# A change to a kernel

A Trainium2 kernel in raw Bass. Each change is traced through the code before it is run; then its result is given, and at the end why.

## The inputs

From the reference program:

~~~python
kernel_name = 'mk_decoder_preln_d4_seqx_r8_1f1ff6'
~~~

The reference program's inputs, by name, type and shape:

~~~text
x: float32 [8, 256, 128]
ctx_1024: float32 [8, 512, 128]
mask_BxSxS2_ik1: int32 [8, 256, 512]
mask_SxS2_ik0: int32 [256, 512]
L0_attn_wq: float32 [128, 1024]
L0_attn_wk_down: float32 [128, 64]
L0_attn_wv_down: float32 [128, 64]
L0_attn_wk_up: float32 [32, 128]
L0_attn_wv_up: float32 [32, 128]
L0_attn_wo: float32 [1024, 128]
L0_xattn_w_q: float32 [128, 128]
L0_xattn_w_k: float32 [128, 128]
L0_xattn_w_v: float32 [128, 128]
L0_xattn_w_o: float32 [128, 128]
L0_ffn_gate_w: float32 [16, 128]
L0_ffn_w1: float32 [16, 128, 512]
L0_ffn_w2: float32 [16, 512, 128]
L1_attn_Wq: float32 [8, 128, 16]
L1_attn_bq: float32 [8, 16]
L1_attn_Wk: float32 [8, 128, 16]
L1_attn_bk: float32 [8, 16]
L1_attn_Wv: float32 [8, 128, 16]
L1_attn_bv: float32 [8, 16]
L1_attn_Wc2q: float32 [8, 16, 8]
L1_attn_bc2q: float32 [8, 8]
L1_attn_Wo: float32 [128, 128]
L1_attn_bo: float32 [128]
L1_attn_g1: float32 [128]
L1_attn_beta1: float32 [128]
L1_attn_g2: float32 [128]
L1_attn_beta2: float32 [128]
L1_attn_W1: float32 [128, 512]
L1_attn_b1: float32 [512]
L1_attn_Wm: float32 [512, 8]
L1_attn_bm: float32 [8]
L1_attn_Wqo: float32 [8, 512]
L1_attn_bqo: float32 [512]
L1_attn_W2: float32 [512, 128]
L1_attn_b2: float32 [128]
L1_xattn_Wq: float32 [128, 128]
L1_xattn_bq: float32 [128]
L1_xattn_Wk: float32 [128, 128]
L1_xattn_bk: float32 [128]
L1_xattn_Wv: float32 [128, 128]
L1_xattn_bv: float32 [128]
L1_xattn_Wo: float32 [128, 128]
L1_xattn_bo: float32 [128]
L1_ffn_gate_query: float32 [16, 128]
L1_ffn_log_temp: float32 []
L1_ffn_w1: float32 [16, 128, 512]
L1_ffn_b1: float32 [16, 512]
L1_ffn_w2: float32 [16, 512, 128]
L1_ffn_b2: float32 [16, 128]
L2_attn_Wq: float32 [128, 1024]
L2_attn_Wkv: float32 [128, 512]
L2_attn_Wo: float32 [1024, 128]
L2_attn_bo: float32 [128]
L2_xattn_Wq: float32 [128, 128]
L2_xattn_bq: float32 [128]
L2_xattn_Wk: float32 [128, 128]
L2_xattn_bk: float32 [128]
L2_xattn_Wv: float32 [128, 128]
L2_xattn_bv: float32 [128]
L2_ffn_gate_w: float32 [8, 128]
L2_ffn_expert_gate: float32 [8, 352, 128]
L2_ffn_expert_up: float32 [8, 352, 128]
L2_ffn_expert_down: float32 [8, 128, 352]
L2_ffn_shared_gate: float32 [352, 128]
L2_ffn_shared_up: float32 [352, 128]
L2_ffn_shared_down: float32 [128, 352]
L3_attn_Wa: float32 [3072, 128]
L3_attn_Wout_w: float32 [128, 1024]
L3_attn_Wout_b: float32 [128]
L3_xattn_Wq: float32 [128, 128]
L3_xattn_bq: float32 [128]
L3_xattn_Wk: float32 [128, 128]
L3_xattn_bk: float32 [128]
L3_xattn_Wv: float32 [128, 128]
L3_xattn_bv: float32 [128]
L3_xattn_Wo: float32 [128, 128]
L3_xattn_bo: float32 [128]
L3_ffn_router_w: float32 [32, 128]
L3_ffn_router_b: float32 [32]
L3_ffn_weights1: float32 [32, 128, 32]
L3_ffn_bias1: float32 [32, 32]
L3_ffn_weights2: float32 [32, 32, 128]
L3_ffn_bias2: float32 [32, 128]
~~~

## The kernel

This version passes the check below. Parts that the changes do not touch are left out, as marked.

~~~python
import concourse.bass as bass
from concourse import mybir
from concourse.alu_op_type import AluOpType as ALU
from contextlib import ExitStack
import struct
import numpy as np
F32 = mybir.dt.float32
BF16 = mybir.dt.bfloat16
I32 = mybir.dt.int32
U32 = mybir.dt.uint32
ACT = mybir.ActivationFunctionType
AX = mybir.AxisListType.X
P = 128
B = 8
S = 256
# ... lines 16 to 26 left out
BANK = 512
# ... lines 28 to 33 left out
        self.sem, self.per_pass = sem, per_pass
# ... lines 35 to 63 left out
class Ahead:
    def __init__(self, nc, ctx, name, kept, w):
        self.kept, self.used, self.w, self.tiles, self.loads, self.own = kept, 0, w, {}, [], True
        self.sem = ctx.enter_context(nc.semaphore(name + "_weights_ahead"))
# ... lines 68 to 78 left out
    def load(self, eng):
        for dst, source in self.loads:
            eng.dma_start(dst, source).then_inc(self.sem, 16)
# ... lines 82 to 131 left out
def attention(nc, x_sb, const, w, cfg, ahead):
# ... lines 133 to 156 left out
    with ExitStack() as ctx:
        sb = lambda n, s, d=F32: ctx.enter_context(nc.sbuf_tensor(cfg["name"] + n, s, d))
        ps = lambda n, s, d=F32: ctx.enter_context(nc.psum_tensor(cfg["name"] + n, s, d))
        sem = Semaphores(nc, ctx, cfg["name"])
# ... lines 161 to 255 left out
        stage = [0 if n < early else later.get(it[0], 1) for n, it in enumerate(items)]
        full = [sem.step(f"full_{st}_", max(1, stage.count(st))) for st in range(5)]
        took = {(who, st): sem.step(f"{who}_took_{st}_", max(1, sum(i[2] == who and stage[n] == st for n, i in enumerate(items))))
                for who in ("act", "dve") for st in range(5)}
        def item(kind, which=0):
            return [n for n, i in enumerate(items) if i[0] == kind][which]
# ... lines 262 to 305 left out
        def order_by_parts():
            front = [("ln", 0), ("ln_rest", 0)]
            for n, it in enumerate(items):
# ... lines 309 to 330 left out
            for i, (kind, k) in enumerate(rear):
# ... lines 332 to 335 left out
                both += [(f[0], f[1], 1) for j, f in enumerate(front) if min(j * places // len(front), len(rear) - 1) == i]
            return both
        def order_by_slots():
# ... lines 339 to 347 left out
            first = {a: n for n, (kind, a, who) in enumerate(items) if kind == "s"}
# ... lines 349 to 357 left out
        both = order_by_slots() if small else order_by_parts()
# ... lines 359 to 361 left out
        bank_of, before = {}, {}
        for pos, (n, off) in enumerate(order):
# ... lines 364 to 406 left out
        with nc.Block() as block:
# ... lines 408 to 495 left out
            def _(dve):
                def masks_and_ready():
                    dve.wait_ge(ready, n_ready)
                    ahead.loaded(dve)
                    if masked and not mask_each:
                        dve.wait_ge(mask_loaded, 32)
                        for m, made_of in enumerate((mask_q[:], mask_k[:, 0])):
# ... lines 503 to 505 left out
                def step(kind, k, b, par):
# ... lines 507 to 515 left out
                    if kind == "ln_rest":
# ... lines 517 to 521 left out
                        if mask_each:
                            wait_step(dve, masks_in, b, 16)
                            two_back(dve, t_full, b)
                            for m, dst in enumerate((mask_q[:], mask_k[:, par])):
                                dve.tensor_scalar(dst.rearrange("p a b -> p (a b)"), mask_in[:, m, :], 1.0, MASKED_FINITE,
# ... lines 527 to 726 left out
            def _(pe):
                def step(kind, k, b, par):
# ... lines 729 to 854 left out
                    if kind in ("values", "values_first", "values_second"):
# ... lines 856 to 867 left out
                        for i, (col, t, q0, nq) in enumerate(pieces):
# ... lines 869 to 882 left out
                        if not small:
                            for i, (col, t, q0, nq) in enumerate(pieces):
# ... lines 885 to 915 left out
def attention_rows(nc, x_sb, const, w, cfg, ahead, follow):
    C, kd = cfg["chunks"], cfg["kd"]
    R = P // kd
# ... lines 919 to 926 left out
    P_RING, T_RING, SUM_RING = 2 * R, 3 * R, 4
# ... lines 928 to 962 left out
    number = {o: n for n, o in enumerate(items)}
# ... lines 964 to 972 left out
    with ExitStack() as ctx:
        sb = lambda n, s, d=F32: ctx.enter_context(nc.sbuf_tensor(name + n, s, d))
        ps = lambda n, s, d=F32: ctx.enter_context(nc.psum_tensor(name + n, s, d))
        sem = Semaphores(nc, ctx, name)
# ... lines 977 to 997 left out
        top = sb("top", [P, SUM_RING, R, QT])
# ... lines 999 to 1021 left out
        rotation_count = {o: n + 1 for n, o in enumerate(rotations)}
# ... lines 1023 to 1030 left out
        def projected(eng, o):
# ... lines 1032 to 1034 left out
            if kind == "q":
                dst = qT[:, par, k * 2:k * 2 + 2, :].rearrange("p c s -> p (c s)")
            elif kind == "k":
                dst = kT[:, par, k * 2:k * 2 + 2, :].rearrange("p c s -> p (c s)")
            elif vcols >= BANK:
                t, c0 = divmod(k * BANK, vcols)
                dst = v[:, par, t, c0:c0 + BANK]
            else:
                dst = v[:, par].rearrange("p t c -> p (t c)")
            return dst, bank[:, 0:dst.shape[1]], took[consumer[kind]]
# ... lines 1045 to 1049 left out
        with nc.Block() as block:
# ... lines 1051 to 1059 left out
            def _(pool):
                if out_bias:
                    ahead.loaded(pool)
                for o in order:
# ... lines 1064 to 1080 left out
                    if rope and kind in ("q", "k"):
                        r = rotation_count[o] - 1
                        pool.wait_ge(swap_done, r + 1)
                        dst = (qT if kind == "q" else kT)[:, b % 2, 2 * k:2 * k + 2, :]
                        pool.tensor_tensor(dst.rearrange("p c s -> p (c s)"), tilted[:, r % 2, 0, :], swapped[:, r % 2, :],
                                           ALU.add).then_inc(rotated, 1)
            @block.vector
            def _(dve):
                if rope:
                    ahead.loaded(dve)
                for o in order:
# ... lines 1092 to 1124 left out
                    elif kind in ("q", "k", "v") and consumer[kind] == "dve":
                        dst, src, took_it = projected(dve, o)
                        dve.tensor_copy(dst, src).then_inc(took_it, 1)
                    if kind == "max":
                        for n, c, j, slot in heads_of(b, k):
                            bank = ps_s[:, n % s_banks, :]
                            dve.wait_ge(s_full, n + 1)
                            if causal:
                                for t in range(QT):
                                    span = bank[:, S * t:S * t + keys_of(t)]
                                    last = dve.tensor_tensor_reduce(span, span, const["causal_min"][:, S - keys_of(t):S], 1.0, -2 * MASKED,
                                                                    ALU.add, ALU.min, accum_out=top[:, slot, j, t:t + 1])
                                last.then_inc(top_done, 1)
                            else:
                                dve.tensor_reduce(top[:, slot, j, :], bank.rearrange("p (t k) -> p t k", t=QT), AX,
# ... lines 1140 to 1161 left out
            def _(act):
                for o in order:
# ... lines 1164 to 1171 left out
                    if kind in ("q", "k", "v") and consumer[kind] == "act":
                        dst, src, took_it = projected(act, o)
                        act.activation(dst, src, ACT.Copy, scale=cfg["q_scale"] if kind == "q" else 1.0).then_inc(took_it, 1)
                    if kind == "exp":
                        for n, c, j, slot in heads_of(b, k):
# ... lines 1177 to 1179 left out
                            for t in range(QT):
                                last = act.activation(probs[:, n % P_RING, t, 0:keys_of(t)], ps_s[:, n % s_banks, S * t:S * t + keys_of(t)],
                                                      ACT.Exp, scale=-1.0, bias=top[:, slot, j, t:t + 1],
# ... lines 1183 to 1197 left out
            def _(pe):
                ahead.loaded(pe)
                for o in order:
# ... lines 1201 to 1269 left out
                    if kind == "values":
# ... lines 1271 to 1276 left out
                        for i, (col, kt, q0, nq) in enumerate(pieces):
# ... lines 1278 to 1291 left out
def attention_masked(nc, x_sb, const, w, name, ahead):
# ... lines 1293 to 1314 left out
    number = {o: n for n, o in enumerate(items)}
# ... lines 1316 to 1319 left out
    with ExitStack() as ctx:
        sb = lambda n, s, d=F32: ctx.enter_context(nc.sbuf_tensor(name + n, s, d))
        ps = lambda n, s, d=F32: ctx.enter_context(nc.psum_tensor(name + n, s, d))
        sem = Semaphores(nc, ctx, name)
# ... lines 1324 to 1332 left out
        top, sums, inverse = sb("top", [P, 2, QT]), sb("sums", [P, 2, QT]), sb("inverse", [P, 2, QT])
# ... lines 1334 to 1353 left out
        with nc.Block() as block:
# ... lines 1355 to 1379 left out
            def _(dve):
                for o in order:
# ... lines 1382 to 1408 left out
                    if kind == "max":
# ... lines 1410 to 1415 left out
                        dve.tensor_reduce(top[:, par, k:k + 1], bank, AX, ALU.min).then_inc(top_done, 1)
# ... lines 1417 to 1425 left out
            def _(act):
                for o in order:
# ... lines 1428 to 1444 left out
                    if kind == "exp":
# ... lines 1446 to 1448 left out
                        act.activation(probs[:, u % 3, :], ps_s[:, u % 4, :], ACT.Exp, scale=-1.0, bias=top[:, par, k:k + 1],
# ... lines 1450 to 1511 left out
def normalize_all(nc, x_sb, xn, xT, const, name, to_dram=(), stored=None, loads=()):
    with ExitStack() as ctx:
        sb = lambda n, s, d=F32: ctx.enter_context(nc.sbuf_tensor(name + n, s, d))
        sem = Semaphores(nc, ctx, name)
# ... lines 1516 to 1522 left out
        with nc.Block() as block:
# ... lines 1524 to 1552 left out
            def _(sp):
                for dst, s, landed in loads:
                    sp.dma_start(dst, s).then_inc(landed, 16)
                for what, dst in to_dram:
# ... lines 1557 to 1559 left out
                    sp.dma_start(dst.rearrange("(t p) d -> p t d", p=P), s[:]).then_inc(stored, 16)
        sem.clear()
def ffn_argmax_experts(nc, x_sb, const, w, cfg):
# ... lines 1563 to 1570 left out
    with ExitStack() as ctx:
        sb = lambda n, s, d=F32: ctx.enter_context(nc.sbuf_tensor(cfg["name"] + n, s, d))
        sem = Semaphores(nc, ctx, cfg["name"])
# ... lines 1574 to 1605 left out
        with nc.Block() as block:
            @block.sync
            def _(sp):
                sp.dma_start(w_r[:], w["w_r"]).then_inc(router_in, 16)
                sp.dma_start(b_r[:], w["b_r"].broadcast_to([P, E])).then_inc(router_in, 16)
                for dst, s in loads:
                    sp.dma_start(dst, s).then_inc(loaded, 16)
# ... lines 1613 to 1626 left out
            def _(dve):
                n_stat = 0
                for n in range(NT // LN_PART):
# ... lines 1630 to 1632 left out
                    for i, t in enumerate(part):
# ... lines 1634 to 1774 left out
def ffn_routed_experts(nc, x_sb, const, w, cfg, follow):
# ... lines 1776 to 1787 left out
    with ExitStack() as ctx:
        sb = lambda n, s, d=F32: ctx.enter_context(nc.sbuf_tensor(cfg["name"] + n, s, d))
        sem = Semaphores(nc, ctx, cfg["name"])
# ... lines 1791 to 1802 left out
        top = sb("top", [P, 4, NT])
# ... lines 1804 to 1843 left out
        with nc.Block() as block:
# ... lines 1845 to 1901 left out
            def _(dve):
                n_stat = 0
                for n in range(NT // LN_PART):
# ... lines 1905 to 1907 left out
                    for i, t in enumerate(part):
# ... lines 1909 to 1931 left out
                chain(dve.tensor_reduce(top[:, 0], lg, AX, ALU.max))
                chain(dve.tensor_tensor(logits[:], lg, spread(top[:, 0]), ALU.subtract))
                dve.wait_ge(exped, 1)
                chain(dve.tensor_reduce(top[:, 1], prob[:], AX, ALU.add))
                chain(dve.reciprocal(top[:, 1], top[:, 1]))
                chain(dve.tensor_tensor(prob[:], prob[:], spread(top[:, 1]), ALU.mult))
                for k in range(TOP):
                    chain(dve.tensor_reduce(top[:, 2 + k], prob[:], AX, ALU.max))
                    chain(dve.tensor_tensor(hot[:, k], prob[:], spread(top[:, 2 + k]), ALU.is_equal))
                    chain(dve.tensor_tensor(hot[:, k], hot[:, k], down, ALU.mult))
                    chain(dve.tensor_reduce(top[:, 0], hot[:, k], AX, ALU.max))
                    chain(dve.tensor_tensor(hot[:, k], hot[:, k], spread(top[:, 0]), ALU.is_equal))
# ... lines 1944 to 1978 left out
                chain(dve.tensor_tensor(top[:, 0], top[:, 2], top[:, 3], ALU.add))
                chain(dve.tensor_scalar(top[:, 0], top[:, 0], 1e-20, None, ALU.add))
                chain(dve.reciprocal(top[:, 0], top[:, 0]))
                for k in range(TOP):
                    chain(dve.tensor_tensor(top[:, 2 + k], top[:, 2 + k], top[:, 0], ALU.mult))
                def products(n):
                    for i, (c0, rows) in enumerate(parts):
# ... lines 1986 to 2019 left out
                for n in range(NT // PART):
                    dve.wait_ge(gathered[n], 16 * TOP)
                    for k in range(TOP):
                        if k >= 1:
                            dve.wait_ge(x_done, PART * (TOP * n + k))
                        for t in range(n * PART, (n + 1) * PART):
                            dve.scalar_tensor_tensor(x_sb[:, t, :], back[:, k, t, :], top[:, 2 + k, t:t + 1], x_sb[:, t, :], ALU.mult,
                                                     ALU.add).then_inc(x_done, 1)
            @block.scalar
            def _(act):
# ... lines 2030 to 2037 left out
                def gates(n):
                    for i, (c0, rows) in enumerate(parts):
# ... lines 2040 to 2057 left out
            def _(pe):
# ... lines 2059 to 2084 left out
                def hidden(n):
# ... lines 2086 to 2093 left out
                    for i, (c0, rows) in enumerate(parts):
# ... lines 2095 to 2100 left out
                def down(n):
# ... lines 2102 to 2105 left out
                    for a in range(2):
                        for i, (c0, rows) in enumerate(parts):
# ... lines 2108 to 2134 left out
def ffn_capacity_experts(nc, x_sb, const, w, cfg, follow):
    E, HID = 16, 512
    CAP = int(1.25 * NT * P / E)
# ... lines 2138 to 2142 left out
    with ExitStack() as ctx:
        sb = lambda n, s, d=F32: ctx.enter_context(nc.sbuf_tensor(cfg["name"] + n, s, d))
        sem = Semaphores(nc, ctx, cfg["name"])
# ... lines 2146 to 2187 left out
        with nc.Block() as block:
# ... lines 2189 to 2228 left out
            def _(dve):
# ... lines 2230 to 2239 left out
                for n in range(NT // LN_PART):
# ... lines 2241 to 2243 left out
                    for i, t in enumerate(part):
# ... lines 2245 to 2356 left out
                        keep_clock(pe, const, ps[:, 2, :], 100)
                    pe.wait_ge(slots_in[e // PART], 16)
                    if e >= 2:
                        pe.wait_ge(rows_out, e - 1)
                    for a in range(2):
                        last = pe.transpose(t_bank(e)[:, a * HALF:(a + 1) * HALF], slots[:, 2 * e + a, 0:P], const["ident"][0:HALF, 0:HALF])
                    last.then_inc(rows_turned, 1)
                def hidden(e):
                    pe.wait_ge(w_in[e // PART], 32 * PART)
                    pe.wait_ge(rows_out, e + 1)
                    for k in range(2):
                        if e >= 2:
                            pe.wait_ge(h_out, 2 * (e - 2) + k + 1)
                        for c in (2 * k, 2 * k + 1):
                            last = pe.matmul(h_bank(e, k)[:, (c % 2) * CAP:(c % 2 + 1) * CAP], w_1[:, e, c * P:(c + 1) * P],
                                             slotsT[:, e % 2, :], start=True, stop=True)
                        last.then_inc(h_full, 1)
                def back_to_model(e):
                    pe.wait_ge(h_out, 2 * e + 2)
                    if e >= 2:
                        pe.wait_ge(y_out, e - 1)
                    for a in range(2):
                        for c in range(HC):
                            last = pe.matmul(y_bank(e)[:, a * P:(a + 1) * P], hT[:, e % 2, c, a * HALF:(a + 1) * HALF], w_2[:, e, c, :],
                                             start=(c == 0), stop=(c == HC - 1))
                    last.then_inc(y_full, 1)
                turn(0)
                turn(1)
                hidden(0)
                for e in range(E):
                    if e + 2 < E:
                        turn(e + 2)
                    if e + 1 < E:
                        hidden(e + 1)
                    back_to_model(e)
        sem.clear()
def ffn_choosing_experts(nc, x_sb, const, w, cfg, follow):
    E, HID, CAP, ROUNDS = 16, 512, int(S * 2.0 / 16), 6
    W_RING, Y_RING, PART = 4, 4, 4
    HC = HID // P
    BQ = P // CAP
    J = B // BQ
    ROWS = J * P
    with ExitStack() as ctx:
        sb = lambda n, s, d=F32: ctx.enter_context(nc.sbuf_tensor(cfg["name"] + n, s, d))
        sem = Semaphores(nc, ctx, cfg["name"])
        xn = sb("xn", [P, NT, P])
        xT = sb("xT", [P, NT * P])
        xn_dram = nc.dram_tensor(cfg["name"] + "xn_dram", (NT * P, P), F32, kind="Internal").ap()
        sum_dram = [nc.dram_tensor(cfg["name"] + n, (NT * P, P), F32, kind="Internal").ap() for n in ("sum_even", "sum_odd")]
        w_r = sb("w_r", [P, E])
        temp = sb("temp", [P, 3])
        loaded, temp_in, stored = sem("loaded"), sem("temp_in"), sem("stored")
        normalize_all(nc, x_sb, xn, xT, const, cfg["name"] + "ln_", [("x", sum_dram[0]), ("xn", xn_dram)], stored,
                      [(w_r[:], w["w_r"], loaded), (temp[:, 0:1], w["log_temp"].broadcast_to([P, 1]), temp_in)])
        w_1 = sb("w_1", [P, W_RING, HID])
        w_2 = sb("w_2", [P, W_RING, HC, P])
        b_1 = sb("b_1", [P, E, HC])
        b_2 = sb("b_2", [1, E, P])
        blank = sb("blank", [P, NT, P])
        odd_sum = sb("odd_sum", [P, NT, P])
        by_token = sb("by_token", [P, QT * B, E])
        lowered = sb("lowered", [P, QT * B, E])
        exps = sb("exps", [P, QT * B, E])
        tok_small = sb("tok_small", [P, 3, QT * B])
        by_pair = sb("by_pair", [P, S])
        pair_exps = sb("pair_exps", [P, S])
        pair_small = sb("pair_small", [P, 4])
        aff = sb("aff", [P, 2, S])
        gates = sb("gates", [P, CAP])
        picks = sb("picks", [P, CAP], U32)
        picks_f = sb("picks_f", [P, 2, CAP])
        gate_col = sb("gate_col", [P, J, E])
        pick_col = sb("pick_col", [P, J, E], U32)
        rows = sb("rows", [P, E * J, P])
        rowsT = sb("rowsT", [P, 2, ROWS])
        hT = sb("hT", [P, 2, HC, ROWS])
        y = sb("y", [P, Y_RING, J, P])
        ps = ctx.enter_context(nc.psum_tensor(cfg["name"] + "ps", [P, 8, BANK], F32))
        start, logit_full = sem("start"), sem("logit_full")
        tok_low, tok_exp, tok_sum, tok_log, tok_new = (sem(n) for n in ("tok_low", "tok_exp", "tok_sum", "tok_log", "tok_new"))
        pair_low, pair_exp, pair_sum, pair_new = (sem(n) for n in ("pair_low", "pair_exp", "pair_sum", "pair_new"))
        to_pair, to_token = sem("to_pair"), sem("to_token")
        top, picked, cols = sem("top"), sem("picked"), sem("cols")
        rows_turned, rows_out = sem("rows_turned"), sem("rows_out")
        gathered = [cfg["pool_dma"](f"L1f_gathered_{n}") for n in range(E // PART)]
        scattered = [cfg["pool_dma"]("L1f_scattered_even"), cfg["pool_dma"]("L1f_scattered_odd")]
        w_in = [sem(f"w_in_{n}_") for n in range(W_RING)]
        biases, blanked, zeroed = sem("biases"), sem("blanked"), sem("zeroed")
        h_full, h_out, y_full, y_out = sem("h_full"), sem("h_out"), sem("y_full"), sem("y_out")
        even_back, odd_back, summed = sem("even_back"), sem("odd_back"), sem("summed")
        t_bank = lambda e: ps[:, 1 + e % 2, 0:ROWS]
        h_bank = lambda e, c: ps[:, 4 + 2 * (e % 2) + c // 2, (c % 2) * ROWS:(c % 2 + 1) * ROWS]
        y_bank = lambda e: ps[:, 3 * (e % 2), :]
        with nc.Block() as block:
            @block.sync
            def _(sp):
                sem.start(sp)
                sp.dma_start(b_1[:], w["b_1"].rearrange("e p c -> p e c")).then_inc(biases, 16)
                sp.dma_start(b_2[:], w["b_2"].rearrange("(a e) d -> a e d", a=1)).then_inc(biases, 16)
                for e in range(E):
                    if e >= W_RING:
                        sp.wait_ge(y_full, e - W_RING + 1)
                    sp.dma_start(w_1[:, e % W_RING, :], w["w_1"][e]).then_inc(w_in[e % W_RING], 16)
                    sp.dma_start(w_2[:, e % W_RING], w["w_2"][e]).then_inc(w_in[e % W_RING], 16)
                    if e == W_RING - 1:
                        sp.wait_ge(blanked, 1)
                        sp.dma_start(sum_dram[1].rearrange("(t p) d -> p t d", p=P), blank[:]).then_inc(zeroed, 16)
                        if follow is not None:
                            follow.load(sp)
                sp.wait_ge(scattered[0], 16 * J * (E // 2))
                sp.dma_start(x_sb[:], sum_dram[0].rearrange("(t p) d -> p t d", p=P)).then_inc(even_back, 16)
                sp.wait_ge(scattered[1], 16 * J * (E // 2))
                sp.dma_start(odd_sum[:], sum_dram[1].rearrange("(t p) d -> p t d", p=P)).then_inc(odd_back, 16)
# ... lines 2471 to 2477 stand in the diff
                        pool.indirect_dma_start(rows[:, e * J + j, :], None, xn_dram,
                                                bass.IndirectOffsetOnAxis(ap=pick_col[:, j, e:e + 1], axis=0)).then_inc(
                                                    gathered[e // PART], 16)
                pool.wait_ge(zeroed, 16)
                for e in range(E):
                    if e >= 2:
                        pool.wait_ge(scattered[e % 2], 16 * J * (e // 2))
                    pool.wait_ge(y_out, e + 1)
                    for j in range(J):
                        pool.indirect_dma_start(sum_dram[e % 2], bass.IndirectOffsetOnAxis(ap=pick_col[:, j, e:e + 1], axis=0),
                                                y[:, e % Y_RING, j, :], None, compute_op=ALU.add).then_inc(scattered[e % 2], 16)
            @block.vector
            def _(dve):
                def spread(a):
                    return a.rearrange("p (t a) -> p t a", a=1).broadcast_to([P, QT * B, E])
                dve.wait_ge(start, 1)
                dve.reciprocal(temp[:, 2:3], temp[:, 1:2]).then_inc(start, 1)
                dve.wait_ge(start, 2)
                dve.wait_ge(logit_full, 1)
                for q in range(QT):
                    dve.tensor_scalar(by_token[:, q * B:(q + 1) * B, :],
                                      ps[:, 0, 0:NT * E].rearrange("p (b q e) -> p q b e", b=B, q=QT)[:, q], temp[:, 2:3],
                                      None, ALU.mult).then_inc(start, 1)
                dve.wait_ge(start, 2 + QT)
                dve.tensor_reduce(tok_small[:, 0], by_token[:], AX, ALU.max).then_inc(tok_low, 1)
                dve.wait_ge(tok_low, 1)
                dve.tensor_tensor(lowered[:], by_token[:], spread(tok_small[:, 0]), ALU.subtract).then_inc(tok_low, 1)
                dve.wait_ge(tok_exp, 1)
                dve.tensor_reduce(tok_small[:, 1], exps[:], AX, ALU.add).then_inc(tok_sum, 1)
                dve.wait_ge(tok_log, 1)
                dve.tensor_tensor(by_token[:], lowered[:], spread(tok_small[:, 2]), ALU.subtract).then_inc(tok_new, 1)
                dve.wait_ge(to_pair, 1)
                dve.tensor_reduce(pair_small[:, 0:1], ps[:, 1, 0:S], AX, ALU.max).then_inc(pair_low, 1)
                dve.wait_ge(pair_low, 1)
                dve.tensor_scalar(pair_small[:, 1:2], pair_small[:, 0:1], -1.0, None, ALU.mult).then_inc(pair_low, 1)
                dve.wait_ge(pair_exp, 1)
                dve.reciprocal(pair_small[:, 3:4], pair_small[:, 2:3]).then_inc(pair_sum, 1)
                dve.wait_ge(pair_sum, 1)
                dve.tensor_scalar(by_pair[:], pair_exps[:], pair_small[:, 3:4], None, ALU.mult).then_inc(pair_new, 1)
                for r in range(1, ROUNDS):
                    token_now = ps[:, 2, 0:S].rearrange("p (t e) -> p t e", e=E)
                    dve.wait_ge(to_token, r)
                    dve.tensor_reduce(tok_small[:, 1], token_now, AX, ALU.add).then_inc(tok_sum, 1)
                    dve.wait_ge(tok_sum, 2 * r)
                    dve.reciprocal(tok_small[:, 2], tok_small[:, 1]).then_inc(tok_sum, 1)
                    dve.wait_ge(tok_sum, 2 * r + 1)
                    dve.tensor_tensor(by_token[:], token_now, spread(tok_small[:, 2]), ALU.mult).then_inc(tok_new, 1)
                    dve.wait_ge(to_pair, r + 1)
                    dve.tensor_reduce(pair_small[:, 2:3], ps[:, 1, 0:S], AX, ALU.add).then_inc(pair_sum, 1)
                    dve.wait_ge(pair_sum, 2 * r)
                    dve.reciprocal(pair_small[:, 3:4], pair_small[:, 2:3]).then_inc(pair_sum, 1)
                    dve.wait_ge(pair_sum, 2 * r + 1)
                    dve.tensor_scalar(by_pair[:] if r + 1 < ROUNDS else aff[:, 0, :], ps[:, 1, 0:S], pair_small[:, 3:4], None,
                                      ALU.mult).then_inc(pair_new, 1)
                dve.wait_ge(pair_new, ROUNDS)
                n = 0
                for k in range(CAP // 8):
                    a, eight = aff[:, k % 2, :], slice(8 * k, 8 * k + 8)
                    dve.max(gates[:, eight], a).then_inc(top, 1)
                    n += 1
                    dve.wait_ge(top, n)
                    dve.max_index(picks[:, eight], gates[:, eight], a).then_inc(top, 1)
                    dve.match_replace(aff[:, 1 - k % 2, :], gates[:, eight], a, -1.0).then_inc(top, 1)
                    n += 2
                    dve.wait_ge(top, n)
                dve.tensor_copy(picks_f[:, 0, :], picks[:]).then_inc(top, 1)
                dve.wait_ge(top, n + 1)
                dve.tensor_scalar(picks_f[:, 1, :], picks_f[:, 0, :], const["first_token"][:, 0:1], None, ALU.add).then_inc(top, 1)
                dve.wait_ge(picked, 1)
                for i, dst in enumerate((pick_col, gate_col)):
                    for q in range(BQ):
                        dve.tensor_copy(dst[CAP * q:CAP * (q + 1)],
                                        ps[0:CAP, 3, i * P:(i + 1) * P].rearrange("c (j q e) -> c q j e", j=J, q=BQ)[:, q]).then_inc(
                                            cols, 1)
                dve.wait_ge(cols, 2 * BQ)
                for e in range(E):
                    dve.wait_ge(y_full, e + 1)
                    if e >= Y_RING:
                        dve.wait_ge(scattered[e % 2], 16 * J * ((e - Y_RING) // 2 + 1))
                    for j in range(J):
                        last = dve.tensor_scalar(y[:, e % Y_RING, j, :], y_bank(e)[:, j * P:(j + 1) * P], gate_col[:, j, e:e + 1],
                                                 None, ALU.mult)
                    last.then_inc(y_out, 1)
                dve.wait_ge(even_back, 16)
                dve.wait_ge(odd_back, 16)
                dve.tensor_tensor(x_sb[:], x_sb[:], odd_sum[:], ALU.add).then_inc(summed, 1)
            @block.scalar
            def _(act):
                act.wait_ge(temp_in, 16)
                act.activation(temp[:, 1:2], temp[:, 0:1], ACT.Exp).then_inc(start, 1)
                act.wait_ge(tok_low, 2)
                act.activation(exps[:], lowered[:], ACT.Exp).then_inc(tok_exp, 1)
                act.wait_ge(tok_sum, 1)
                act.activation(tok_small[:, 2], tok_small[:, 1], ACT.Ln).then_inc(tok_log, 1)
                act.wait_ge(pair_low, 2)
                act.activation(pair_exps[:], ps[:, 1, 0:S], ACT.Exp, bias=pair_small[:, 1:2],
                               accum_out=pair_small[:, 2:3]).then_inc(pair_exp, 1)
                act.wait_ge(biases, 32)
                def turned_copy(e):
                    act.wait_ge(rows_turned, e + 1)
                    if e >= 2:
                        act.wait_ge(h_full, 2 * (e - 1))
                    act.activation(rowsT[:, e % 2, :], t_bank(e), ACT.Copy).then_inc(rows_out, 1)
                turned_copy(0)
                for e in range(E):
                    if e + 1 < E:
                        turned_copy(e + 1)
                    if e >= 2:
                        act.wait_ge(y_full, e - 1)
                    for k in range(2):
                        act.wait_ge(h_full, 2 * e + k + 1)
                        for c in (2 * k, 2 * k + 1):
                            last = act.activation(hT[:, e % 2, c, :], h_bank(e, c), ACT.Gelu_apprx_tanh, bias=b_1[:, e, c:c + 1])
                        last.then_inc(h_out, 1)
            @block.tensor
            def _(pe):
                pe.wait_ge(loaded, 16)
                for t in range(NT):
                    last = pe.matmul(ps[:, 0, t * E:(t + 1) * E], xT[:, t * P:(t + 1) * P], w_r[:], start=True, stop=True)
                last.then_inc(logit_full, 1)
                for r in range(ROUNDS):
                    pe.wait_ge(tok_new, r + 1)
                    for q in range(QT):
                        last = pe.transpose(ps[:, 1, q * P:(q + 1) * P],
                                            by_token[:, q * B:(q + 1) * B, :].rearrange("p b e -> p (b e)"), const["ident"][:])
                    last.then_inc(to_pair, 1)
                    if r + 1 < ROUNDS:
                        pe.wait_ge(pair_new, r + 1)
                        for q in range(QT):
                            last = pe.transpose(ps[:, 2, q * P:(q + 1) * P], by_pair[:, q * P:(q + 1) * P], const["ident"][:])
                        last.then_inc(to_token, 1)
                pe.wait_ge(top, 3 * (CAP // 8) + 2)
                pe.transpose(ps[0:CAP, 3, 0:P], picks_f[:, 1, :], const["ident"][:])
                pe.transpose(ps[0:CAP, 3, P:2 * P], gates[:], const["ident"][:]).then_inc(picked, 1)
                pe.wait_ge(biases, 32)
                def turn(e):
                    if e == 0:
                        keep_clock(pe, const, ps[:, 1, :], 50)
                    pe.wait_ge(gathered[e // PART], 16 * J * PART)
                    if e >= 2:
                        pe.wait_ge(rows_out, e - 1)
                    for j in range(J):
                        last = pe.transpose(t_bank(e)[:, j * P:(j + 1) * P], rows[:, e * J + j, :], const["ident"][:])
                    last.then_inc(rows_turned, 1)
                def hidden(e):
                    pe.wait_ge(w_in[e % W_RING], 32 * (e // W_RING + 1))
                    pe.wait_ge(rows_out, e + 1)
                    for k in range(2):
                        if e >= 2:
                            pe.wait_ge(h_out, 2 * (e - 2) + k + 1)
                        for c in (2 * k, 2 * k + 1):
                            last = pe.matmul(h_bank(e, c), w_1[:, e % W_RING, c * P:(c + 1) * P], rowsT[:, e % 2, :], start=True, stop=True)
                        last.then_inc(h_full, 1)
                def back(e):
                    pe.wait_ge(h_out, 2 * e + 2)
                    if e >= 2:
                        pe.wait_ge(y_out, e - 1)
                    for j in range(J):
                        out = y_bank(e)[:, j * P:(j + 1) * P]
                        for c in range(HC):
                            pe.matmul(out, hT[:, e % 2, c, j * P:(j + 1) * P], w_2[:, e % W_RING, c, :], start=(c == 0), stop=False)
                        last = pe.matmul(out, const["ones"][0:1, :], b_2[:, e, :], start=False, stop=True)
                    last.then_inc(y_full, 1)
                turn(0)
                turn(1)
                hidden(0)
                for e in range(E):
                    if e + 2 < E:
                        turn(e + 2)
                    if e + 1 < E:
                        hidden(e + 1)
                    back(e)
        sem.clear()
def attention_fidelity(nc, x_sb, y_all, const, w, name, tail_loads, tail_loaded, ahead, follow):
    H, HD, NQ = 8, 16, 8
    PAIRS, GROUPS, RING3 = H // 2, 2, 3
    HALF, TILT, SIN_PART, EPS_COS = 0.5, 0.1, 10.0, 1e-8
    SMALL = HALF * TILT
    EDGE = SMALL * (1.0 - 2.0 ** -20)
    QK_SCALE = -HALF * HD ** -0.5
    LN_STEPS = 3 * QT + 1
    G = B * GROUPS
    P_RING, T_RING = 4, 8
    COPIES = ("act", "dve")
    copy_engine = lambda n: COPIES[n % len(COPIES)]
    order = []
    def put(kind, b, k=0):
        if 0 <= b < B:
            order.append((kind, b, k))
    for b in range(-3, B):
        put("cw", b, 0)
        for h in range(H):
            put("sin", b, h)
        put("norms", b + 1)
        put("cw", b, 1)
        put("x", b + 2)
        put("weigh", b, 0)
        put("exp", b, 0)
        put("q", b + 2)
        put("weigh", b, 1)
        put("turn", b, 0)
        put("cw", b, 2)
        put("exp", b, 1)
        put("rows", b + 1)
        put("k", b + 2)
        put("weigh", b, 2)
        put("turn", b, 1)
        put("cw", b, 3)
        put("qc", b + 1)
        put("inverse", b, 0)
        put("exp", b, 2)
        put("c", b + 2)
        put("weigh", b, 3)
        put("turn", b, 2)
        put("dots", b + 1, 0)
        put("values", b, 0)
        put("spread", b, 0)
# ... lines 2695 to 2714 left out
    number = {o: n for n, o in enumerate(items)}
# ... lines 2716 to 2720 left out
    wide_number = {o: n for n, o in enumerate(wides)}
# ... lines 2722 to 2725 left out
    with ExitStack() as ctx:
        sb = lambda n, s, d=F32: ctx.enter_context(nc.sbuf_tensor(name + n, s, d))
        ps = lambda n, s, d=F32: ctx.enter_context(nc.psum_tensor(name + n, s, d))
        sem = Semaphores(nc, ctx, name)
# ... lines 2730 to 2749 left out
        top, sums = sb("top", [P, 2, H, QT]), sb("sums", [P, 2, H, QT])
# ... lines 2751 to 2790 left out
        with nc.Block() as block:
            @block.sync
            def _(sp):
                if ahead.own:
                    ahead.load(sp)
                for dst, s in tail_loads:
                    sp.dma_start(dst, s).then_inc(tail_loaded, 16)
# ... lines 2798 to 2867 left out
            def _(dve):
# ... lines 2869 to 2871 left out
                for o in order:
# ... lines 2873 to 2934 left out
                    if kind == "weigh":
# ... lines 2936 to 2942 left out
                        for a in range(2):
# ... lines 2944 to 2946 left out
                            for t in range(QT):
                                part = work[:, par, h, t * S:(t + 1) * S]
                                last = dve.tensor_tensor_reduce(part, bank[:, t * S:(t + 1) * S], part, 1.0, -2 * MASKED, ALU.add, ALU.min,
                                                                accum_out=top[:, par, h, t:t + 1])
# ... lines 2951 to 2976 left out
            def _(act):
                act.wait_ge(scaled, 2)
                for o in order:
# ... lines 2980 to 2984 left out
                    if kind in ("q", "k"):
# ... lines 2986 to 2988 left out
                        dst, bias, factor = (qT, b_qs, QK_SCALE) if kind == "q" else (kT, b_k, 1.0)
                        for c in range(GROUPS):
                            last = act.activation(dst[:, b % RING3, c, :], ps_m[:, c * S:(c + 1) * S], ACT.Identity, scale=factor,
# ... lines 2992 to 3007 left out
                    if kind == "exp":
                        for h in (2 * k, 2 * k + 1):
# ... lines 3010 to 3013 left out
                            for t in range(QT):
                                last = act.activation(probs[:, n % P_RING, t, :], work[:, par, h, t * S:(t + 1) * S], ACT.Exp, scale=-1.0,
                                                      bias=top[:, par, h, t:t + 1], accum_out=sums[:, par, h, t:t + 1])
# ... lines 3017 to 3031 left out
            def _(pe):
# ... lines 3033 to 3035 left out
                for o in order:
# ... lines 3037 to 3072 left out
                    if kind == "c":
# ... lines 3074 to 3077 left out
                        for a, (src, wts) in enumerate(((qT, w_cs), (kT, w_c))):
# ... lines 3079 to 3087 left out
                    if kind == "qc":
                        pe.wait_ge(hat_done, b + 1)
                        banks = wide_banks(o)
                        for a, src in enumerate((q_hat[:, par], c_tok[:, par, 1])):
# ... lines 3092 to 3152 left out
    sem = Semaphores(nc, ctx, name)
# ... lines 3154 to 3160 left out
def fidelity_tail(nc, x_sb, y_all, const, t, name):
# ... lines 3162 to 3165 left out
    with ExitStack() as ctx:
        sb = lambda n, s: ctx.enter_context(nc.sbuf_tensor(name + n, s, F32))
        ps = lambda n, s: ctx.enter_context(nc.psum_tensor(name + n, s, F32))
        sem = t["semaphores"]
# ... lines 3170 to 3188 left out
        with nc.Block() as block:
# ... lines 3190 to 3196 left out
                pool.wait_ge(t["sem"], LOADED)
# ... lines 3198 to 3213 left out
            def _(dve):
# ... lines 3215 to 3225 left out
                def normalize(dst, src, which, i):
                    dve.wait_ge(powered, which * NB + i + 1)
                    for a in range(i * TB, (i + 1) * TB):
                        dve.tensor_scalar(dst[:, a, :], src[:, a, :], mean_var[:, which, a, 0:1], rstd[:, which, a:a + 1],
# ... lines 3230 to 3277 left out
                act.wait_ge(t["sem"], LOADED)
# ... lines 3279 to 3294 left out
                pe.wait_ge(t["sem"], LOADED)
# ... lines 3296 to 3342 left out
        sem = Semaphores(nc, own, "start_")
# ... lines 3344 to 3360 left out
def decoder(nc, x, out, const_in, layers):
    experts = {"L0f": ffn_capacity_experts, "L1f": ffn_choosing_experts, "L2f": ffn_routed_experts, "L3f": ffn_argmax_experts}
    with ExitStack() as ctx:
# ... lines 3364 to 3367 left out
        for n, name in enumerate(ORDER):
# ... lines 3369 to 3456 left out
def layouts(I):
# ... lines 3458 to 3495 left out
    for i,(c0,n) in enumerate([(0,128),(128,128),(256,96)]): wd[:n,:,i]=dt[:,c0:c0+n].transpose(1,0,2)
# ... lines 3497 to 3563 left out
~~~

## The check

Each version is built for the chip and then run in the instruction-level simulator with its race detector on. The run must end, and the outputs must be finite and agree with the reference within bounds. A version can fail by a data race, a semaphore race, a deadlock, NaN or inf, wrong values, a read of memory that it has not written, or a refusal by the build. The simulator fills memory that was never written with NaN and refuses most reads of bytes that still belong to an earlier tile. The race detector takes semaphore waits and drains, with what follows from them, as order. Queue order serves between TensorE's matmuls and transposes, except in the row-tile case below; on another engine it does not order a compute instruction's write after an earlier compute instruction's read, whatever the distance. It also counts as data races, when nothing orders them, two engines on one PSUM bank and 32-partition quadrant, reads included; two matmuls from different row tiles of one tiling mode into one bank and quadrant; and two Pool instructions in which different Q7 cores both read or both write the same 16 partitions, the cores being counted from each operand's start partition. A wait on an engine's compute instruction covers its earlier compute instructions. Most reads of SBUF or PSUM bytes last written under another tensor's name are refused, padding included.

## Change 1, to the kernel above

~~~diff
--- before.py
+++ after.py
@@ -2471,7 +2471,7 @@
             @block.gpsimd
             def _(pool):
                 pool.memset(blank[:], 0.0).then_inc(blanked, 1)
-                pool.wait_ge(cols, 4 * 2)
+                pool.wait_ge(cols, BQ)
                 pool.wait_ge(stored, 32)
                 for e in range(E):
                     for j in range(J):
~~~

### Trace

1. The diff has one hunk, in the `@block.gpsimd` body of `ffn_choosing_experts`. `pool.wait_ge(cols, 4 * 2)` becomes `pool.wait_ge(cols, BQ)`. It touches semaphore `cols`, and through it the buffers that the counting copies write (`pick_col`, `gate_col`) and read (PSUM bank 3 of `ps`).

2. Constants: S = 256, so `CAP = int(256 * 2.0 / 16)` = 32, `BQ = P // CAP` = 4, `J = B // BQ` = 2. The wait falls from 8 to 4.

3. Who increments `cols`? Only DVE: `for i, dst in enumerate((pick_col, gate_col))`, then `for q in range(BQ)`, one `then_inc(cols, 1)` for each copy. Counts 1 to 4 are the `pick_col` copies (q = 0..3, partitions 32q to 32q+31); counts 5 to 8 are the `gate_col` copies.

4. Are the gather offsets complete at 4? The gathers read `pick_col[:, j, e:e + 1]`, whose four partition blocks are written by counts 1 to 4. A wait on an engine's compute instruction covers its earlier compute instructions, so all 128 partitions are written. Pool never reads `gate_col`; DVE reads it after its own `dve.wait_ge(cols, 2 * BQ)`, which is 8. The data that Pool needs are in place.

5. Can different increments meet the value 4? All eight come from one engine in queue order, and the fourth is always the `pick_col` copy with q = 3. There is no semaphore ambiguity; the clear is after the block.

6. What else did the wait for 8 order? The four `gate_col` copies read `ps[0:CAP, 3, P:2 * P]`: bank 3, partitions 0 to 31, columns 128 to 255. The `pick_col` copies read columns 0 to 127 of the same bank. Who writes bank 3 next? `y_bank = lambda e: ps[:, 3 * (e % 2), :]`, so e = 0 uses bank 0 and e = 1 uses bank 3. `back(1)` writes `y_bank(1)[:, 0:128]` and `[:, 128:256]` on all 128 partitions, which overlap the bytes read by the `gate_col` copies.

7. Which waits stand on PE before `back(1)`? After `picked` the order is: `biases` 32 (SP loads), `turn(0)`, `turn(1)`, `hidden(0)`, `turn(2)`, `hidden(1)`, `back(0)`, `turn(3)`, `hidden(2)`, `back(1)`. The turns wait on `gathered[0]` at 16·2·4 = 128 and, for e = 2 and 3, on `rows_out` at 1 and 2. The hiddens wait on `w_in`, `rows_out` and, for e = 2, `h_out` at 1 and 2. `back(0)` waits on `h_out` 2 and `back(1)` on `h_out` 4. The `y_out` wait in `back` needs `e >= 2`, so it does not cover e = 1.

8. Do any of those carry DVE's counts 5 to 8? `rows_out` and `h_out` come from ACT, whose waits here are `rows_turned` and `h_full`, both from PE. `w_in` comes from SP, which for its first four experts has no DVE wait; its `blanked` wait is met by Pool's memset before the `cols` wait. `gathered[0]` comes from Pool's DMAs, behind `cols` and `stored`. So the path from the `gate_col` reads to `back(1)` was `cols` >= 8, then gathers, then `gathered[0]`, then PE. At 4 that path covers the `pick_col` reads only.

9. Could the earlier `top` or `picked` wait close it? Those precede the copies: PE waits on `top` before its transposes into bank 3, and DVE waits on `picked` before reading. Neither orders a later PE write after the copies. DVE's `y_full` wait orders DVE after PE, the wrong direction for this pair.

10. Do other banks matter? `back(0)` writes bank 0, last read by DVE for the logits, well before `top`. The turns write banks 1 and 2, whose DVE reads also precede `top`. Banks 4 to 7 take the hiddens and are not read by DVE here. Only bank 3 is exposed.

11. In time the four small copies would likely finish during the gather, so values would probably be right. The detector counts order from waits, not distance. The Trainium skill, on PSUM, says that a TensorE write and a VectorE read in the same bank and quadrant must be kept apart by a semaphore. Here `gate_col` reads and `back(1)` matmuls share bank 3, quadrant 0.

12. Weighing: shapes, operands and counts are legal, nothing deadlocks, and the offsets are complete. The one fault, present on every schedule as a missing order, is the DVE read of bank 3 against PE's write in `back(1)`. The forecast is a data race.

Verdict before the run: it fails with a data race (chance of passing: 6 in 100).

### Result

The version failed with a data race.

~~~text
PsumBankConflict: PSUM bank conflict (core 0): PE WRITE(L1f_ps) and the earlier DVE READ(L1f_ps) both use PSUM bank 3, partitions 0-31, and nothing orders them: the earlier instruction is DVE instruction #2394 and engine PE is only synchronized with DVE instructions through #2390.
Prior Instruction I-16685 : DVE TensorCopy out=[dt.float32@L1f_gate_col_set+3072:[[32, 32], [1, 32]]] in=[dt.float32@L1f_ps_set+1712:[[4096, 32], [64, 2], [1, 16]]]  update:S[L1f_cols]++1
Current Instruction I-17069 :  PE Matmult wait:S[L1f_h_out]>=4 out=[dt.float32@L1f_ps_set+1536:[[4096, 128], [1, 128]]] in=[dt.float32@L1f_w_2_set+512:[[2048, 128], [1, 128]], dt.float32@L1f_hT_set+1024:[[2048, 128], [1, 128]]] start_tensor_calc=True stop_tensor_calc=False tile_size=(128, 128) tile_position=(0, 0) 
~~~

## Trying a fix

Steps 6 to 8 found this. DVE #2394 is the eighth `cols` copy, reading bank 3 at 1712 for `gate_col`; PE, synchronized through #2390, the fourth, writes from 1536 in `back(1)`. PE needs its own wait for `cols` at 8 there; Pool keeps `BQ`.

~~~diff
--- before.py
+++ after.py
@@ -2631,4 +2631,6 @@
                 def back(e):
                     pe.wait_ge(h_out, 2 * e + 2)
+                    if e == 1:
+                        pe.wait_ge(cols, 2 * BQ)
                     if e >= 2:
                         pe.wait_ge(y_out, e - 1)
~~~

The new wait puts all eight copies before the first expert matmul in bank 3, and later ones follow in PE order. DVE reaches count 8 after `picked`, before it waits on `y_full`, so no cycle arises. Pool's wait at 4 stays sound because the later increments come from the same engine in order. Banks 0, 1 and 2 were last read before `top`; a second hidden fault is unlikely. Chance of passing: 95 in 100.

The patched version passed the check.

The run confirms the placement: PE's wait for all eight counts orders the bank 3 reads before `back(1)`. It cures the fault and keeps Pool's wait at `BQ`; PE gives up only running `back(1)` before the copies end. The forecast's "Banks 0, 1 and 2 were last read before `top`" is true only of the reads before the expert work: ACT reads banks 1 and 2 later, in `turned_copy`. The patched version was not run on a chip.

## Why change 1 failed

The deciding rule is in the message and the Trainium skill's PSUM page: two engines on one bank and quadrant need a semaphore between them. Before the change, Pool's wait for eight passed that order to PE through `gathered`. On a chip nothing orders the pair, and an overlap would raise `PSUM_COLLISION` and spoil data; whether the timing ever overlaps there is not run, and the gathers make it unlikely.

The trace in hindsight. The forecast was right. Steps 6 to 8 decided it, and they hold: the `gate_col` reads of bank 3, its reuse by `y_bank(1)`, and the waits on PE before `back(1)`. The result settles the doubt of step 9, that no earlier wait closes the gap. Step 11's view that values would probably be right stays a guess on timing, not run. Step 7 passes over `keep_clock` in `turn(0)`, whose body is left out; the message shows that no wait in it closes the gap. The patched version passed with one wait more on PE, which bears out that bank 3 was the only exposed bank, as step 10 said.

To carry over. When a wait on a count is lowered to what its own consumer needs, list which other reads and writes the higher count ordered, here PSUM reads that a third engine relied on through that consumer before reusing the bank.
